# A change to a kernel

A Trainium2 kernel in raw Bass. Each change is traced through the code before it is run; then its result is given, and at the end why.

## The inputs

The reference program's inputs, by name, type and shape:

~~~text
L0_attn_out: float32 [16, 512, 128]
L0_attn_W_write: float32 [128, 128]
L0_attn_W_read: float32 [128, 128]
L0_attn_decay: float32 [2]
L0_attn_log_alpha: float32 [2]
L0_ffn_router_w: float32 [8, 128]
L0_ffn_w1: float32 [8, 256, 128]
L0_ffn_b1: float32 [8, 256]
L0_ffn_w2: float32 [8, 128, 256]
L0_ffn_b2: float32 [8, 128]
L0_c: float32 [16, 128]
L0_wmod: float32 [128, 768]
~~~

## The kernel

This version passes the check below. Parts that the changes do not touch are left out, as marked.

~~~python
from contextlib import ExitStack
import concourse.bass as bass
from concourse import mybir
F32 = mybir.dt.float32
F32R = mybir.dt.float32r
U32 = mybir.dt.uint32
ALU = mybir.AluOpType
ACT = mybir.ActivationFunctionType
P = 128
EPS = 1e-5
GATE_FLOOR = 0.25
E_CONST = 2.718281828459045
SA, CA, GA, SB, CB, GB = range(6)
HALVES = 2
class Batch:
    def __init__(self, pair, k=0):
        self.n = pair * 2 + k
        self.par = k % 2
        self.half = pair + k // 2
    def next(self):
        later = Batch(0, 0)
        later.n, later.par, later.half = self.n + 1, 1 - self.par, self.half + self.par
        return later
def wait(engine, semaphore, value):
    if isinstance(value, int) and value <= 0:
        return
    engine.wait_ge(semaphore, value)
def stand_alone(engine, passed):
    engine.sem_inc(passed, 1)
def adaln_retention_moe(nc, x, w_write, w_read, decay, log_alpha, router_w, w1, b1, w2, b2, c, wmod, out):
    B, T, D = x.shape
    H = decay.shape[0]
    DH = D // H
    E, F = b1.shape
    NC = T // P
    NM = 6
    EH = E * HALVES
    assert D == P and F == HALVES * P and T == 512 and H == 2 and EH == 16 and B % 2 == 0
    LAST = (B - 4) // 2
    PIECES = 4
    EP = E // PIECES
    combine_dram = nc.dram_tensor("combine_rows", [2, NC, E, P], F32, kind="Internal").ap()
    with ExitStack() as ctx:
        def sb(name, shape, dt=F32):
            return ctx.enter_context(nc.sbuf_tensor(name, shape, dt))
        def psum(name, shape):
            return ctx.enter_context(nc.psum_tensor(name, shape, F32))
        def sem(name):
            return ctx.enter_context(nc.semaphore(name))
        ident = sb("ident", [P, P])
        ones = sb("ones", [P, P])
        minus_half = sb("minus_half", [P, 4])
# ... lines 53 to 66 left out
        dtmp = sb("dtmp", [P, 4, 3])
        gelu_warm = sb("gelu_warm", [P, 3])
        loggam = sb("loggam", [P, 3])
        chunk_decay = sb("chunk_decay", [P, 1])
        c_sb = sb("c_sb", [B, P])
# ... lines 72 to 132 left out
        ps_mid = [psum(f"ps_mid{i}", [P, T]) for i in range(2)]
        ps_y = [psum(f"ps_y{i}", [P, T]) for i in range(2)]
        bank0 = psum("bank0", [P, T])
        bank1 = psum("bank1", [P, T])
        bank2 = psum("bank2", [P, T])
        bank3 = psum("bank3", [P, T])
        N_SMALL = 5
        N_DECAY = 1 + 2 * H
# ... lines 141 to 163 left out
        def chunks(ap):
            return ap.rearrange("p (c d) -> p c d", d=P)
# ... lines 166 to 180 left out
        weights_turned = sem("weights_turned")
        weights_hi = sem("weights_hi")
# ... lines 183 to 195 left out
        ln_moments = [sem(f"ln_moments{i}") for i in range(2)]
        scores_masked = sem("scores_masked")
        wk_scaled = sem("wk_scaled")
        updates_masked = sem("updates_masked")
        states_ready = sem("states_ready")
        z_ready = sem("z_ready")
        x1_ready = sem("x1_ready")
        h2_lo_ready = sem("h2_lo_ready")
        logits_copied = sem("logits_copied")
        router_step = sem("router_step")
        dve_passed = sem("dve_passed")
        sp_passed = sem("sp_passed")
        gap_ready = sem("gap_ready")
        hot_scaled = sem("hot_scaled")
        combine_ready = sem("combine_ready")
        g_lo_ready = sem("g_lo_ready")
        y_weighted = sem("y_weighted")
        f_scaled = sem("f_scaled")
        out_ready = sem("out_ready")
        eps_added = [sem(f"eps_added{i}") for i in range(2)]
        rstd_ready = [sem(f"rstd_ready{i}") for i in range(2)]
        normalized = [sem(f"normalized{i}") for i in range(2)]
        pool_passed = sem("pool_passed")
        rk_scaled = sem("rk_scaled")
        ga_h_ready = sem("ga_h_ready")
        gap_exp_ready = sem("gap_exp_ready")
        y_added = sem("y_added")
        ROUTER_STEPS = 7
        START = 12
        PREPARE = ({12: (0,), 13: (1,), 15: (2,)}, {4: (3, 4), 5: (5, 6), 6: (7,)})
        def first(a):
            return isinstance(a.n, int) and a.n == 0
        def blocks_of(q):
            hi, lo = (w1_hi, w1_lo) if q < 4 else (w2_hi, w2_lo)
            es = slice(4 * (q % 4), 4 * (q % 4) + 4)
            return (ps_mid + ps_y)[q % 4], hi[:, es, :], lo[:, es, :]
        def run_slots(engine, slot):
            slot(None, None, Batch(0, 0), None, PREPARE[0])
            slot(None, Batch(0, 0), Batch(0, 1), None, PREPARE[1])
            slot(Batch(0, 0), Batch(0, 1), Batch(0, 2), None)
            for k in (1, 2):
                slot(Batch(0, k), Batch(0, k + 1), Batch(0, k + 2), Batch(0, k - 1))
            with engine.Fori(1, LAST, 1) as pair:
                for k in (1, 2):
                    slot(Batch(pair, k), Batch(pair, k + 1), Batch(pair, k + 2), Batch(pair, k - 1))
            slot(Batch(LAST, 1), Batch(LAST, 2), Batch(LAST, 3), Batch(LAST, 0))
            slot(Batch(LAST, 2), Batch(LAST, 3), None, Batch(LAST, 1))
            slot(Batch(LAST, 3), None, None, Batch(LAST, 2))
            slot(None, None, None, Batch(LAST, 3))
        with nc.Block() as block:
            @block.sync
            def _(sp):
                sp.dma_start(c_sb[:], c).then_inc(s_c, 16)
                sp.dma_start(chunks(x_in[:, 0, :]), x_rows[0]).then_inc(x_loaded[0], 16)
                sp.dma_start(wmod_sb[:], wmod).then_inc(s_wmod, 16)
                sp.dma_start(decay_all[:], decay.partition_broadcast(P)).then_inc(s_decay, 16)
                for h in range(H):
                    rows = slice(h * DH, (h + 1) * DH)
                    sp.dma_start(decay_row[rows, :], decay[h:h + 1].partition_broadcast(DH)).then_inc(s_decay, 16)
                    sp.dma_start(alpha_row[rows, :], log_alpha[h:h + 1].partition_broadcast(DH)).then_inc(s_decay, 16)
                for dst, src in ((ww_sb, w_write), (wr_sb, w_read), (rw_sb, router_w), (b2_sb, b2)):
                    sp.dma_start(dst[:], src).then_inc(s_small, 16)
                sp.dma_start(b1_sb[:], b1.rearrange("e (a f) -> (e a) f", a=HALVES)).then_inc(s_small, 16)
                sp.dma_start(chunks(x_in[:, 1, :]), x_rows[1]).then_inc(x_loaded[1], 16)
                for q in range(4):
                    es = slice(4 * q, 4 * q + 4)
                    sp.dma_start(w1_raw[:, es, :],
                                 w1.rearrange("e (a f) h -> f (e a) h", a=HALVES)[:, es, :]).then_inc(w1_loaded, 16)
                for q in range(4):
                    es = slice(2 * q, 2 * q + 2)
                    sp.dma_start(w2_raw[:, es, :], w2.rearrange("e h f -> h e f")[:, es, :]).then_inc(w2_loaded, 16)
                def hold(semaphore, value):
                    wait(sp, semaphore, value)
                    stand_alone(sp, sp_passed)
                def load_x(a):
                    hold(x1_ready, a.n - 1)
                    sp.dma_start(chunks(x_in[:, a.par, :]), x_rows[a.n]).then_inc(x_loaded[a.par], 16)
                def store(f):
                    hold(out_ready, f.n + 1)
                    sp.dma_start(out_rows[f.n], chunks(out_sb[:, f.par, :])).then_inc(out_stored[f.par], 16)
                def spread_combine(a):
                    hold(combine_copied, a.n + 1)
                    for j in range(PIECES):
                        hold(combine_loaded[a.par][j], 16 * a.half)
                    sp.dma_start(combine_dram[a.par].rearrange("c e t -> (c e) t"),
                                 combine_t[:]).then_inc(combine_stored, 16)
                    hold(combine_stored, 16 * (a.n + 1))
                    hold(y_weighted, E * (a.n - 1))
                    for j in range(PIECES):
                        es = slice(j * EP, (j + 1) * EP)
                        sp.dma_start(combine_all[:, a.par, :, es, :],
                                     combine_dram[a.par, :, es, :].partition_broadcast(P)).then_inc(
                                         combine_loaded[a.par][j], 16)
                def slot(b, late, early, f, prepare={}):
                    if f is not None:
                        store(f)
                    if isinstance(late, Batch) and early is not None and not (isinstance(early.n, int) and early.n == B - 1):
                        load_x(early.next())
                    if late is not None:
                        spread_combine(late)
                run_slots(sp, slot)
                for i in range(2):
                    sp.wait_ge(out_stored[i], 16 * (B // 2))
            @block.tensor
            def _(pe):
                mm, turn = nc.tensor.matmul, nc.tensor.transpose
                def w1_block(m, k):
                    if k == 0:
                        if first(m):
                            pe.wait_ge(weights_lo, 8)
                        pe.wait_ge(h2_hi_ready, m.n + 1)
                        pe.wait_ge(h2_lo_ready, m.n + 1)
                    wait(pe, g_hi_ready, EH * m.n + k - 1)
                    dst = ps_mid[k % 2][:]
                    mm(dst, w1_hi[:, k, :], h2_hi[:, m.par, :], start=True, stop=False)
                    mm(dst, w1_hi[:, k, :], h2_lo[:, m.par, :], start=False, stop=False)
                    mm(dst, w1_lo[:, k, :], h2_hi[:, m.par, :], start=False, stop=True).then_inc(mid_ready, 1)
                def w2_block(b, k):
                    e = k // 2
                    if k % 2 == 0:
                        wait(pe, y_weighted, E * b.n + e - 1)
                    pe.wait_ge(g_lo_ready, EH * b.n + k + 1)
                    dst = ps_y[e % 2][:]
                    mm(dst, w2_hi[:, k, :], g_hi[:, k % 4, :], start=(k % 2 == 0), stop=False)
                    mm(dst, w2_hi[:, k, :], g_lo[:, k % 4, :], start=False, stop=False)
                    mm(dst, w2_lo[:, k, :], g_hi[:, k % 4, :], start=False, stop=(k % 2 == 1)).then_inc(y_parts, 1)
                def turn_four(dst, src, done):
                    for i in range(NC):
                        last = turn(dst[:, i * P:(i + 1) * P], src[:, i * P:(i + 1) * P], ident[:])
                    last.then_inc(done, 1)
                def turn_xhat(a):
                    pe.wait_ge(normalized[0], a.n + 1)
                    wait(pe, z_ready, a.n)
                    turn_four(bank0, xhat[:, 0, :], xhat_turned)
                def turn_ffn(f, late):
                    pe.wait_ge(f_scaled, f.n + 1)
                    if late is not None:
                        pe.wait_ge(values_copied, late.n + 1)
                    else:
                        pe.wait_ge(logits_copied, B)
                    turn_four(bank1, f_t, ffn_turned)
                def scores(a):
                    pe.wait_ge(h_ready, a.n + 1)
                    if first(a):
                        pe.wait_ge(small_ready, 1)
                    wait(pe, h2_hi_ready, a.n)
                    wait(pe, reads_copied, a.n)
                    for i in range(NC):
                        for h in range(H):
                            rows = slice(h * DH, (h + 1) * DH)
                            last = mm([bank2, bank3][h][:, i * P:(i + 1) * P], h_t[rows, i * P:(i + 1) * P],
                                      h_t[rows, i * P + 1:(i + 1) * P + 1], start=True, stop=True)
                    last.then_inc(scores_ready, 1)
                    for i in range(NC - 1):
                        last = turn(bank0[:, i * P:(i + 1) * P], h_t[:, i * P:(i + 1) * P], ident[:])
                    last.then_inc(wk_turned, 1)
                def values(a):
                    wait(pe, logits_copied, a.n)
                    for i in range(NC):
                        last = mm(bank1[:, i * P:(i + 1) * P], h_t[:, i * P + 1:(i + 1) * P + 1], wwt[:],
                                  start=True, stop=True)
                    last.then_inc(values_ready, 1)
                def updates(a):
                    pe.wait_ge(wk_scaled, a.n + 1)
                    pe.wait_ge(values_copied, a.n + 1)
                    pe.wait_ge(scores_masked, a.n + 1)
                    for i in range(NC - 1):
                        last = mm(bank2[:, i * P:(i + 1) * P], wk_g[:, i * P:(i + 1) * P], v_sb[:, i * P:(i + 1) * P],
                                  start=True, stop=True)
                    last.then_inc(updates_ready, 1)
                def reads(a):
                    pe.wait_ge(states_ready, 2 * (a.n + 1))
                    wait(pe, combine_copied, a.n)
                    pe.wait_ge(rk_scaled, a.n + 1)
                    for i in range(NC):
                        cols = slice(i * P, (i + 1) * P)
                        if i:
                            mm(bank3[:, cols], state[:, i - 1, :], rk_g[:, (i - 1) * P:i * P], start=True, stop=False)
                        for h in range(H):
                            last = mm(bank3[h * DH:(h + 1) * DH, cols], v_sb[:, i * P + h * DH:i * P + (h + 1) * DH],
                                      kept[:, h, cols], start=(i == 0), stop=True)
                    last.then_inc(reads_ready, 1)
                def mix(a):
                    pe.wait_ge(reads_copied, a.n + 1)
                    mm(bank0[:], wrt[:], r_t[:], start=True, stop=True).then_inc(mixed_ready, 1)
                def turn_z(a):
                    pe.wait_ge(z_ready, a.n + 1)
                    wait(pe, out_ready, a.n - 1)
                    turn_four(bank1, z_t, z_turned)
                def turn_xhat2(a):
                    pe.wait_ge(normalized[1], a.n + 1)
                    turn_four(bank2, xhat[:, 1, :], xhat2_turned)
                def router(a):
                    pe.wait_ge(h2_ready, a.n + 1)
                    for i in range(NC):
                        last = mm(bank1[:, i * E:(i + 1) * E], h2[:, i * P:(i + 1) * P], rwt[:], start=True, stop=True)
                    last.then_inc(logits_ready, 1)
                def turn_combine(a, early):
                    pe.wait_ge(combine_ready, a.n + 1)
                    if early is not None:
                        pe.wait_ge(scores_masked, early.n + 1)
                    turn(bank3[0:NC * E, 0:P], combine[:].rearrange("p c e -> p (c e)"),
                         ident[:]).then_inc(combine_turned, 1)
                def turn_weights(q):
                    bank, _, _ = blocks_of(q)
                    pe.wait_ge(w1_loaded if q < 4 else w2_loaded, 64)
                    wait(pe, weights_lo, q - 3)
                    for j in range(4):
                        eh = 4 * (q % 4) + j
                        src = w1_raw[:, eh, :] if q < 4 else w2_raw[:, eh // 2, (eh % 2) * P:(eh % 2 + 1) * P]
                        last = turn(bank[:, j * P:(j + 1) * P], src, ident[:])
                    last.then_inc(weights_turned, 1)
                early_parts = {10: turn_xhat, 12: scores, 13: values}
                late_parts = {1: reads, 2: mix, 4: turn_z, 9: turn_xhat2, 11: router}
                def slot(b, late, early, f, prepare={}):
                    for k in range(EH):
                        if b is not None and k + 2 < EH:
                            w1_block(b, k + 2)
                        elif late is not None and b is not None and k + 2 >= EH:
                            w1_block(late, k + 2 - EH)
                        elif late is not None and b is None and k == START:
                            w1_block(late, 0)
                            w1_block(late, 1)
                        if late is not None and k in late_parts:
                            late_parts[k](late)
                        if early is not None and k in early_parts:
                            early_parts[k](early)
                        for q in prepare.get(k, ()):
                            turn_weights(q)
                        if late is not None and k == 14:
                            turn_combine(late, early)
                        if f is not None and k == 3:
                            turn_ffn(f, late)
                        if b is not None:
                            w2_block(b, k)
                        if early is not None and k == 15:
                            updates(early)
                pe.wait_ge(s_pool, 2)
                pe.wait_ge(silu_ready, 1)
                nc.tensor.transpose(bank3[:, NM * B:(NM + 1) * B], silu_c[:, 3, :], ident[0:B, 0:B]).then_inc(s_turn, 1)
                pe.wait_ge(s_wmod, 16)
                pe.wait_ge(silu_copied, 1)
                for j in range(NM):
                    last = nc.tensor.matmul(bank3[:, j * B:(j + 1) * B], wmod_sb[:, j * P:(j + 1) * P], silu_ct[:],
                                            start=True, stop=True)
                last.then_inc(s_turn, 1)
                pe.wait_ge(s_small, 16 * N_SMALL)
                nc.tensor.transpose(bank2[:, 0:P], ww_sb[:], ident[:])
                nc.tensor.transpose(bank2[:, P:2 * P], wr_sb[:], ident[:])
                nc.tensor.transpose(bank2[:, 256:256 + E], rw_sb[:], ident[0:E, 0:E])
                nc.tensor.transpose(bank2[:, 272:272 + EH], b1_sb[:], ident[0:EH, 0:EH])
                nc.tensor.transpose(bank2[:, 288:288 + E], b2_sb[:], ident[0:E, 0:E]).then_inc(s_turn, 1)
                run_slots(pe, slot)
            @block.scalar
            def _(act):
                def hidden(m, k):
                    s = EH * m.n + k
                    act.wait_ge(mid_ready, s + 1)
                    wait(act, g_lo_ready, s - 3)
                    nc.scalar.activation(g[:, k % 4, :], ps_mid[k % 2][:], ACT.Gelu,
                                         bias=b1t[:, k:k + 1]).then_inc(g_ready, 1)
                    wait(act, y_parts, s - 3)
                    nc.scalar.activation(g_hi[:, k % 4, :], ps_mid[k % 2][:], ACT.Gelu,
                                         bias=b1t[:, k:k + 1]).then_inc(g_hi_ready, 1)
                def modulated_h(a):
                    act.wait_ge(xhat_turned, a.n + 1)
                    act.wait_ge(cur_ready, a.n + 1)
                    wait(act, values_ready, a.n)
                    wait(act, rk_scaled, a.n)
                    wait(act, ga_h_ready, a.n)
                    nc.scalar.activation(h_t[:, 1:1 + T], bank0[:], ACT.Identity, bias=cur[:, a.par, SA:SA + 1],
                                         scale=cur[:, a.par, CA:CA + 1]).then_inc(h_ready, 1)
                    if first(a):
                        decay_powers()
                def decay_powers():
                    act.wait_ge(log_gamma_ready, 1)
                    act.wait_ge(lag_clipped, 1)
                    for h in range(H):
                        nc.scalar.activation(mask[:, h, :], lag[:], ACT.Exp, scale=loggam[:, h:h + 1]).then_inc(mask_powers, 1)
                    act.wait_ge(s_pool, 4)
                    for h in range(H):
                        nc.scalar.activation(wk_decay[:, :, h * DH:(h + 1) * DH],
                                             back[:].rearrange("p (a b) -> p a b", a=3), ACT.Exp,
                                             scale=loggam[:, h:h + 1])
                    nc.scalar.activation(rk_decay[:], steps[:], ACT.Exp, scale=loggam[:, H:H + 1])
                    nc.scalar.activation(chunk_decay[:], loggam[:, H:H + 1], ACT.Exp,
                                         scale=float(P)).then_inc(powers_ready, 1)
                def copy_values(a):
                    act.wait_ge(values_ready, a.n + 1)
                    wait(act, reads_ready, a.n)
                    nc.scalar.activation(v_sb[:], bank1[:], ACT.Copy).then_inc(values_copied, 1)
                def copy_reads(a):
                    act.wait_ge(reads_ready, a.n + 1)
                    wait(act, mixed_ready, a.n)
                    nc.scalar.activation(r_t[:], bank3[:], ACT.Copy).then_inc(reads_copied, 1)
                def modulated_h2(a):
                    act.wait_ge(xhat2_turned, a.n + 1)
                    wait(act, logits_ready, a.n)
                    wait(act, h2_lo_ready, a.n)
                    bias, scale = cur[:, a.par, SB:SB + 1], cur[:, a.par, CB:CB + 1]
                    nc.scalar.activation(h2[:], bank2[:], ACT.Identity, bias=bias, scale=scale).then_inc(h2_ready, 1)
                    wait(act, mid_ready, EH * (a.n - 1))
                    nc.scalar.activation(h2_hi[:, a.par, :], bank2[:], ACT.Identity, bias=bias,
                                         scale=scale).then_inc(h2_hi_ready, 1)
                def copy_combine(a):
                    act.wait_ge(combine_turned, a.n + 1)
                    wait(act, combine_stored, 16 * a.n)
                    nc.scalar.activation(combine_t[:], bank3[0:NC * E, 0:P], ACT.Copy).then_inc(combine_copied, 1)
                def weights_high(q):
                    bank, hi, _ = blocks_of(q)
                    act.wait_ge(weights_turned, q + 1)
                    nc.scalar.activation(hi, chunks(bank[:]), ACT.Copy).then_inc(weights_hi, 1)
                early_parts = {10: modulated_h, 13: copy_values}
                late_parts = {1: copy_reads, 9: modulated_h2, 14: copy_combine}
                def slot(b, late, early, f, prepare={}):
                    for k in range(EH):
                        if b is not None and k + 2 < EH:
                            hidden(b, k + 2)
                        elif late is not None and b is not None and k + 2 >= EH:
                            hidden(late, k + 2 - EH)
                        elif late is not None and b is None and k == START:
                            nc.scalar.activation(gelu_warm[:], loggam[:], ACT.Gelu)
                            hidden(late, 0)
                            hidden(late, 1)
                        if late is not None and k in late_parts:
                            late_parts[k](late)
                        if early is not None and k in early_parts:
                            early_parts[k](early)
                        for q in prepare.get(k, ()):
                            weights_high(q)
                act.wait_ge(s_c, 16)
                nc.scalar.activation(silu_c[:, 0, :], c_sb[:], ACT.Exp, scale=-1.0).then_inc(exp_c_ready, 1)
                act.wait_ge(s_decay, 16 * N_DECAY)
                nc.scalar.activation(dtmp[:, 0, 0:H], decay_all[:], ACT.Exp, scale=-1.0)
                nc.scalar.activation(dtmp[:, 0, H:H + 1], decay_row[:], ACT.Exp, scale=-1.0)
                nc.scalar.activation(alpha_row[:], alpha_row[:], ACT.Exp).then_inc(exp_decay_ready, 1)
                act.wait_ge(gamma_ready, 1)
                nc.scalar.activation(loggam[:], dtmp[:, 2, :], ACT.Ln).then_inc(log_gamma_ready, 1)
                run_slots(act, slot)
            @block.vector
            def _(dve):
                tt, ts, stt = nc.vector.tensor_tensor, nc.vector.tensor_scalar, nc.vector.scalar_tensor_tensor
                def split(m, k):
                    s = EH * m.n + k
                    dve.wait_ge(g_hi_ready, s + 1)
                    wait(dve, y_parts, s - 3)
                    tt(g_lo[:, k % 4, :], g[:, k % 4, :], g_hi[:, k % 4, :].bitcast(F32),
                       ALU.subtract).then_inc(g_lo_ready, 1)
                def weigh(b, e):
                    dve.wait_ge(y_parts, EH * b.n + 2 * e + 2)
                    if e % EP == 0:
                        dve.wait_ge(combine_loaded[b.par][e // EP], 16 * (b.half + 1))
                    wait(dve, y_added, (E - 1) * b.n + {0: -1, 1: 0, 2: 1}.get(e, e - 2))
                    stt(out=chunks(y_w[:, e % 2, :]), in0=chunks(ps_y[e % 2][:]), scalar=b2t[:, e:e + 1],
                        in1=combine_all[:, b.par, :, e, :], op0=ALU.add, op1=ALU.mult).then_inc(y_weighted, 1)
                def statistics(a, which, src):
                    for i in range(NC):
                        last = nc.vector.bn_stats(stats[:, which, i, :], src[:, i * P:(i + 1) * P])
                    last.then_inc(ln_stats[which], 1)
                def aggregate(a, which):
                    dve.wait_ge(ln_stats[which], a.n + 1)
                    wait(dve, normalized[which], a.n)
                    stand_alone(dve, dve_passed)
                    for i in range(NC):
                        last = nc.vector.bn_aggr(moments[:, which, i, :], stats[:, which, i, :])
                    last.then_inc(ln_moments[which], 1)
                def start(a):
                    dve.wait_ge(x_loaded[a.par], 16 * (a.half + 1))
                    statistics(a, 0, x_in[:, a.par, :])
                    aggregate(a, 0)
                def pick_modulation(a):
                    if first(a):
                        modulation()
                    wait(dve, z_ready, a.n - 1)
                    nc.vector.tensor_copy(cur[:, a.par, :], mods[:, a.n, :]).then_inc(cur_ready, 1)
                    if first(a):
                        small_weights()
                def mask_scores(a):
                    dve.wait_ge(scores_ready, a.n + 1)
                    if first(a):
                        dve.wait_ge(s_mask, H)
                        dve.wait_ge(powers_ready, 1)
                    wait(dve, reads_ready, a.n)
                    tt(kept[:, 0, :], bank2[:], mask[:, 0, :], ALU.mult)
                    tt(kept[:, 1, :], bank3[:], mask[:, 1, :], ALU.mult).then_inc(scores_masked, 1)
                def scale_wk(a):
                    dve.wait_ge(wk_turned, a.n + 1)
                    wait(dve, updates_ready, a.n)
                    tt(chunks(wk_g[:]), chunks(bank0[:, 0:3 * P]), wk_decay[:], ALU.mult).then_inc(wk_scaled, 1)
                def states(a):
                    dve.wait_ge(updates_ready, a.n + 1)
                    wait(dve, reads_ready, a.n)
                    tt(state[:], chunks(bank2[:, 0:3 * P]), same_head[:], ALU.mult).then_inc(updates_masked, 1)
                    dve.wait_ge(updates_masked, a.n + 1)
                    for i in (1, 2):
                        stt(out=state[:, i, :], in0=state[:, i - 1, :], scalar=chunk_decay[:], in1=state[:, i, :],
                            op0=ALU.mult, op1=ALU.add).then_inc(states_ready, 1)
                        dve.wait_ge(states_ready, 2 * a.n + i)
                def gate_mixed(a):
                    dve.wait_ge(mixed_ready, a.n + 1)
                    dve.wait_ge(ga_h_ready, a.n + 1)
                    wait(dve, z_turned, a.n)
                    stt(out=z_t[:], in0=bank0[:], scalar=cur[:, a.par, GA:GA + 1], in1=ga_h[:], op0=ALU.mult,
                        op1=ALU.add).then_inc(z_ready, 1)
                def residual(a):
                    dve.wait_ge(z_turned, a.n + 1)
                    tt(x1[:, a.par, :], x_in[:, a.par, :], bank1[:], ALU.add).then_inc(x1_ready, 1)
                    dve.wait_ge(x1_ready, a.n + 1)
                    statistics(a, 1, x1[:, a.par, :])
                def aggregate_x1(a):
                    aggregate(a, 1)
# ... lines 607 to 619 left out
                def route_indices(a):
                    done = ROUTER_STEPS * a.n
                    for i in range(NC):
                        last = nc.vector.max_index(top_idx[:, i, :], top_val[:, i, :], logits[:, i, :])
                    last.then_inc(router_step, 1)
                    dve.wait_ge(router_step, done + 2)
                    nc.vector.tensor_copy(top_f[:], top_idx[:, :, 0:2]).then_inc(router_step, 1)
                    dve.wait_ge(router_step, done + 3)
                    for j in range(2):
                        last = tt(hot[:, j, :, :], expert_ids[:], top_f[:, :, j:j + 1].to_broadcast([P, NC, E]), ALU.is_equal)
                    last.then_inc(router_step, 1)
# ... lines 631 to 646 left out
                def scale_ffn(f):
                    dve.wait_ge(y_added, (E - 1) * (f.n + 1))
                    ts(f_t[:], y_sum[:], mods[:, f.n, GB:GB + 1], None, ALU.mult).then_inc(f_scaled, 1)
                def finish(f):
                    dve.wait_ge(ffn_turned, f.n + 1)
                    wait(dve, out_stored[f.par], 16 * f.half)
                    tt(out_sb[:, f.par, :], x1[:, f.par, :], bank1[:], ALU.add).then_inc(out_ready, 1)
                def modulation():
                    dve.wait_ge(s_turn, 2)
                    nc.vector.tensor_copy(mods[:].rearrange("p b j -> p j b"),
                                          bank3[:, 0:NM * B].rearrange("p (j b) -> p j b", j=NM)).then_inc(s_dve0, 1)
                    dve.wait_ge(s_dve0, 5)
                    for j in (CA, CB):
# ... lines 660 to 662 left out
                        nc.vector.tensor_scalar(gate_tmp[:, i, 0, :], mods[:, :, j], -1.0, None, ALU.mult)
                        last = nc.vector.tensor_scalar(gate_tmp[:, i, 1, :], mods[:, :, j], 0.0, 2.0, ALU.is_ge, ALU.mult)
                    last.then_inc(s_dve0, 1)
                    dve.wait_ge(s_dve0, 6)
                    for i, j in gates:
                        last = nc.vector.tensor_tensor(gate_tmp[:, i, 2, :], gate_tmp[:, i, 0, :], mods[:, :, j], ALU.max)
                    last.then_inc(s_dve0, 1)
                    dve.wait_ge(s_dve0, 7)
                    for i, j in gates:
                        last = nc.vector.tensor_scalar(gate_tmp[:, i, 3, :], gate_tmp[:, i, 2, :], GATE_FLOOR, None, ALU.max)
                    last.then_inc(s_dve0, 1)
                    dve.wait_ge(s_dve0, 8)
                    for i, j in gates:
                        last = nc.vector.scalar_tensor_tensor(out=mods[:, :, j], in0=gate_tmp[:, i, 1, :], scalar=-1.0,
                                                              in1=gate_tmp[:, i, 3, :], op0=ALU.add, op1=ALU.mult)
                    last.then_inc(s_dve0, 1)
                    dve.wait_ge(s_dve0, 9)
                def small_weights():
                    dve.wait_ge(s_turn, 3)
                    nc.vector.tensor_copy(wwt[:], bank2[:, 0:P])
                    nc.vector.tensor_scalar(wrt[:], bank2[:, P:2 * P], alpha_row[:], None, ALU.mult)
                    nc.vector.tensor_copy(rwt[:], bank2[:, 256:256 + E])
                    nc.vector.tensor_copy(b1t[:], bank2[:, 272:272 + EH])
                    nc.vector.tensor_copy(b2t[:], bank2[:, 288:288 + E]).then_inc(small_ready, 1)
                def weights_low(q):
                    bank, hi, lo = blocks_of(q)
                    dve.wait_ge(weights_hi, q + 1)
                    tt(lo, chunks(bank[:]), hi.bitcast(F32), ALU.subtract).then_inc(weights_lo, 1)
                early_parts = {1: start, 9: pick_modulation, 13: mask_scores, 14: scale_wk, 15: states}
                late_parts = {2: gate_mixed, 4: residual, 5: aggregate_x1, 11: route, 12: route_indices, 13: route_end}
                def slot(b, late, early, f, prepare={}):
                    for k in range(EH):
                        if b is not None and k + 1 < EH:
                            split(b, k + 1)
                        elif late is not None and k + 1 == EH:
                            split(late, 0)
                        if f is not None and k == 0:
                            weigh(f, E - 1)
                        if b is not None and k % 2 == 0 and k:
                            weigh(b, k // 2 - 1)
                        if f is not None and k == 2:
                            scale_ffn(f)
                        if late is not None and k in late_parts:
                            late_parts[k](late)
                        if early is not None and k in early_parts and not (k == 1 and first(early)):
                            early_parts[k](early)
                        if f is not None and k == 3:
                            finish(f)
                        for q in prepare.get(k, ()):
                            weights_low(q)
                nc.vector.memset(h_t[:, 0:1], 0.0)
                nc.vector.memset(same_head[:], 0.0).then_inc(s_dve0, 1)
                dve.wait_ge(s_dve0, 1)
                for h in range(H):
                    nc.vector.memset(same_head[h * DH:(h + 1) * DH, :, h * DH:(h + 1) * DH], 1.0)
                dve.wait_ge(exp_c_ready, 1)
                nc.vector.tensor_scalar(silu_c[:, 1, :], silu_c[:, 0, :], 1.0, None, ALU.add).then_inc(s_dve0, 1)
                dve.wait_ge(s_dve0, 2)
                nc.vector.reciprocal(silu_c[:, 2, :], silu_c[:, 1, :]).then_inc(s_dve0, 1)
                dve.wait_ge(s_dve0, 3)
                nc.vector.tensor_tensor(silu_c[:, 3, :], silu_c[:, 2, :], c_sb[:], ALU.mult).then_inc(silu_ready, 1)
                start(Batch(0, 0))
                dve.wait_ge(s_turn, 1)
                nc.vector.tensor_copy(silu_ct[:], bank3[:, NM * B:(NM + 1) * B]).then_inc(silu_copied, 1)
                dve.wait_ge(exp_decay_ready, 1)
                nc.vector.tensor_scalar(dtmp[:, 1, :], dtmp[:, 0, :], 1.0, None, ALU.add).then_inc(s_dve0, 1)
# ... lines 729 to 731 left out
                nc.vector.tensor_scalar(lag[:], lag[:], 0.0, None, ALU.max).then_inc(lag_clipped, 1)
                run_slots(dve, slot)
            @block.gpsimd
            def _(pool):
# ... lines 736 to 751 left out
                def split_h2(a):
                    pool.wait_ge(h2_hi_ready, a.n + 1)
                    wait(pool, mid_ready, EH * (a.n - 1))
                    nc.gpsimd.tensor_tensor(h2_lo[:, a.par, :], h2[:], h2_hi[:, a.par, :].bitcast(F32),
                                            ALU.subtract).then_inc(h2_lo_ready, 1)
                def triangle():
                    for h in range(H):
                        pool.wait_ge(mask_powers, h + 1)
                        nc.gpsimd.affine_select(out=mask[:, h, :], in_=mask[:, h, :], compare_op=ALU.is_gt, fill=0.0,
                                                base=0, pattern=[[0, NC], [1, P]], channel_multiplier=-1).then_inc(s_mask, 1)
                def scale_h(a):
                    pool.wait_ge(h_ready, a.n + 1)
                    if first(a):
                        triangle()
                        pool.wait_ge(powers_ready, 1)
                    wait(pool, reads_ready, a.n)
                    wait(pool, z_ready, a.n)
                    nc.gpsimd.tensor_tensor(rk_g[:], h_t[:, 1 + P:1 + T], rk_decay[:], ALU.mult).then_inc(rk_scaled, 1)
                    nc.gpsimd.tensor_scalar(ga_h[:], h_t[:, 1:1 + T], cur[:, a.par, GA:GA + 1], 0.0, ALU.mult,
                                            ALU.add).then_inc(ga_h_ready, 1)
                def exp_gap(a):
                    pool.wait_ge(gap_ready, a.n + 1)
                    wait(pool, combine_ready, a.n)
                    nc.gpsimd.tensor_tensor(gap_exp[:], e_base[:], gap[:], ALU.pow).then_inc(gap_exp_ready, 1)
                def add_y(b, e):
                    n = (E - 1) * b.n + e
                    pool.wait_ge(y_weighted, E * b.n + e + 1)
                    if e == 1:
                        wait(pool, f_scaled, b.n)
                        nc.gpsimd.tensor_tensor(y_sum[:], y_w[:, 0, :], y_w[:, 1, :], ALU.add).then_inc(y_added, 1)
                    else:
                        pool.wait_ge(y_added, n - 1)
                        nc.gpsimd.tensor_tensor(y_sum[:], y_sum[:], y_w[:, e % 2, :], ALU.add).then_inc(y_added, 1)
                def slot(b, late, early, f, prepare={}):
                    for k in range(EH):
                        if f is not None and k == 0:
                            add_y(f, E - 1)
                        if b is not None and k % 2 == 0 and k >= 4:
                            add_y(b, k // 2 - 1)
                        if early is not None and k == 1:
                            normalize(early, 0, x_in[:, early.par, :], xhat_turned)
                        if late is not None and k == 5:
                            normalize(late, 1, x1[:, late.par, :], xhat2_turned)
                        if late is not None and k == 9:
                            split_h2(late)
                        if late is not None and k == 11:
                            exp_gap(late)
                        if early is not None and k == 11:
                            scale_h(early)
                nc.gpsimd.memset(ones[:], 1.0).then_inc(s_pool, 1)
                nc.gpsimd.memset(minus_half[:], -0.5)
                nc.gpsimd.memset(eps_tile[:], EPS)
                nc.gpsimd.memset(zeros[:], 0.0)
                nc.gpsimd.memset(e_base[:], E_CONST)
                pool.wait_ge(s_pool, 1)
                nc.gpsimd.affine_select(out=ident[:], in_=ones[:], compare_op=ALU.is_equal, fill=0.0, base=0,
                                        pattern=[[-1, P]], channel_multiplier=1).then_inc(s_pool, 1)
                nc.gpsimd.iota(lag[:], pattern=[[0, NC], [1, P]], base=-1, channel_multiplier=-1,
                               allow_small_or_imprecise_dtypes=True).then_inc(s_pool, 1)
                nc.gpsimd.iota(steps[:], pattern=[[0, 3], [1, P]], base=0, channel_multiplier=0,
                               allow_small_or_imprecise_dtypes=True)
                nc.gpsimd.iota(back[:], pattern=[[0, 3 * DH]], base=P - 1, channel_multiplier=-1,
                               allow_small_or_imprecise_dtypes=True)
                nc.gpsimd.iota(expert_ids[:], pattern=[[0, NC], [1, E]], base=0, channel_multiplier=0,
                               allow_small_or_imprecise_dtypes=True).then_inc(s_pool, 1)
                pool.wait_ge(s_pool, 4)
                run_slots(pool, slot)
_INS = ["L0_attn_out", "L0_attn_W_write", "L0_attn_W_read", "L0_attn_decay", "L0_attn_log_alpha",
        "L0_ffn_router_w", "L0_ffn_w1", "L0_ffn_b1", "L0_ffn_w2", "L0_ffn_b2", "L0_c", "L0_wmod"]
def kernel(**inputs):
# ... lines 822 to 826 left out
    for name in _INS:
        a = np.ascontiguousarray(inputs[name])
        arrays[f"in_{name}"] = a
        args.append(nc.dram_tensor(f"in_{name}", a.shape, mybir.dt.from_np(a.dtype), kind="ExternalInput").ap())
    shape = inputs["L0_attn_out"].shape
    out = nc.dram_tensor("out_0", shape, F32, kind="ExternalOutput").ap()
# ... lines 833 to 836 left out
~~~

## The check

Each version is built for the chip and then run in the instruction-level simulator with its race detector on. The run must end, and the outputs must be finite and agree with the reference within bounds. A version can fail by a data race, a semaphore race, a deadlock, NaN or inf, wrong values, a read of memory that it has not written, or a refusal by the build. The simulator fills memory that was never written with NaN and refuses most reads of bytes that still belong to an earlier tile.

## Change 1, to the kernel above

~~~diff
--- before.py
+++ after.py
@@ -223,6 +223,8 @@
         ROUTER_STEPS = 7
         START = 12
         PREPARE = ({12: (0,), 13: (1,), 15: (2,)}, {4: (3, 4), 5: (5, 6), 6: (7,)})
+        BUSY_FIRST, BUSY_MODULATION = 8, 4
+        BUSY = ({13: 0, 15: 4}, {1: 6, 2: 5, 6: 8, 11: 4})
         def first(a):
             return isinstance(a.n, int) and a.n == 0
         def blocks_of(q):
@@ -230,8 +232,8 @@
             es = slice(4 * (q % 4), 4 * (q % 4) + 4)
             return (ps_mid + ps_y)[q % 4], hi[:, es, :], lo[:, es, :]
         def run_slots(engine, slot):
-            slot(None, None, Batch(0, 0), None, PREPARE[0])
-            slot(None, Batch(0, 0), Batch(0, 1), None, PREPARE[1])
+            slot(None, None, Batch(0, 0), None, PREPARE[0], BUSY[0])
+            slot(None, Batch(0, 0), Batch(0, 1), None, PREPARE[1], BUSY[1])
             slot(Batch(0, 0), Batch(0, 1), Batch(0, 2), None)
             for k in (1, 2):
                 slot(Batch(0, k), Batch(0, k + 1), Batch(0, k + 2), Batch(0, k - 1))
@@ -286,7 +288,7 @@
                         sp.dma_start(combine_all[:, a.par, :, es, :],
                                      combine_dram[a.par, :, es, :].partition_broadcast(P)).then_inc(
                                          combine_loaded[a.par][j], 16)
-                def slot(b, late, early, f, prepare={}):
+                def slot(b, late, early, f, prepare={}, busy={}):
                     if f is not None:
                         store(f)
                     if isinstance(late, Batch) and early is not None and not (isinstance(early.n, int) and early.n == B - 1):
@@ -319,6 +321,9 @@
                     mm(dst, w2_hi[:, k, :], g_hi[:, k % 4, :], start=(k % 2 == 0), stop=False)
                     mm(dst, w2_hi[:, k, :], g_lo[:, k % 4, :], start=False, stop=False)
                     mm(dst, w2_lo[:, k, :], g_hi[:, k % 4, :], start=False, stop=(k % 2 == 1)).then_inc(y_parts, 1)
+                def keep_busy(n, bank=ps_y[1]):
+                    for _ in range(n):
+                        mm(bank[:, 0:P], ident[:], ident[:], start=True, stop=True)
                 def turn_four(dst, src, done):
                     for i in range(NC):
                         last = turn(dst[:, i * P:(i + 1) * P], src[:, i * P:(i + 1) * P], ident[:])
@@ -407,7 +412,7 @@
                     last.then_inc(weights_turned, 1)
                 early_parts = {10: turn_xhat, 12: scores, 13: values}
                 late_parts = {1: reads, 2: mix, 4: turn_z, 9: turn_xhat2, 11: router}
-                def slot(b, late, early, f, prepare={}):
+                def slot(b, late, early, f, prepare={}, busy={}):
                     for k in range(EH):
                         if b is not None and k + 2 < EH:
                             w1_block(b, k + 2)
@@ -422,6 +427,7 @@
                             early_parts[k](early)
                         for q in prepare.get(k, ()):
                             turn_weights(q)
+                        keep_busy(busy.get(k, 0), ps_y[1] if late is None or k < 2 else bank3)
                         if late is not None and k == 14:
                             turn_combine(late, early)
                         if f is not None and k == 3:
@@ -431,6 +437,7 @@
                         if early is not None and k == 15:
                             updates(early)
                 pe.wait_ge(s_pool, 2)
+                keep_busy(BUSY_FIRST)
                 pe.wait_ge(silu_ready, 1)
                 nc.tensor.transpose(bank3[:, NM * B:(NM + 1) * B], silu_c[:, 3, :], ident[0:B, 0:B]).then_inc(s_turn, 1)
                 pe.wait_ge(s_wmod, 16)
@@ -439,6 +446,7 @@
                     last = nc.tensor.matmul(bank3[:, j * B:(j + 1) * B], wmod_sb[:, j * P:(j + 1) * P], silu_ct[:],
                                             start=True, stop=True)
                 last.then_inc(s_turn, 1)
+                keep_busy(BUSY_MODULATION)
                 pe.wait_ge(s_small, 16 * N_SMALL)
                 nc.tensor.transpose(bank2[:, 0:P], ww_sb[:], ident[:])
                 nc.tensor.transpose(bank2[:, P:2 * P], wr_sb[:], ident[:])
@@ -488,6 +496,8 @@
                     act.wait_ge(reads_ready, a.n + 1)
                     wait(act, mixed_ready, a.n)
                     nc.scalar.activation(r_t[:], bank3[:], ACT.Copy).then_inc(reads_copied, 1)
+                    if first(a):
+                        load_gelu()
                 def modulated_h2(a):
                     act.wait_ge(xhat2_turned, a.n + 1)
                     wait(act, logits_ready, a.n)
@@ -497,6 +507,8 @@
                     wait(act, mid_ready, EH * (a.n - 1))
                     nc.scalar.activation(h2_hi[:, a.par, :], bank2[:], ACT.Identity, bias=bias,
                                          scale=scale).then_inc(h2_hi_ready, 1)
+                def load_gelu():
+                    nc.scalar.activation(gelu_warm[:], loggam[:], ACT.Gelu)
                 def copy_combine(a):
                     act.wait_ge(combine_turned, a.n + 1)
                     wait(act, combine_stored, 16 * a.n)
@@ -507,14 +519,13 @@
                     nc.scalar.activation(hi, chunks(bank[:]), ACT.Copy).then_inc(weights_hi, 1)
                 early_parts = {10: modulated_h, 13: copy_values}
                 late_parts = {1: copy_reads, 9: modulated_h2, 14: copy_combine}
-                def slot(b, late, early, f, prepare={}):
+                def slot(b, late, early, f, prepare={}, busy={}):
                     for k in range(EH):
                         if b is not None and k + 2 < EH:
                             hidden(b, k + 2)
                         elif late is not None and b is not None and k + 2 >= EH:
                             hidden(late, k + 2 - EH)
                         elif late is not None and b is None and k == START:
-                            nc.scalar.activation(gelu_warm[:], loggam[:], ACT.Gelu)
                             hidden(late, 0)
                             hidden(late, 1)
                         if late is not None and k in late_parts:
@@ -690,7 +701,7 @@
                     tt(lo, chunks(bank[:]), hi.bitcast(F32), ALU.subtract).then_inc(weights_lo, 1)
                 early_parts = {1: start, 9: pick_modulation, 13: mask_scores, 14: scale_wk, 15: states}
                 late_parts = {2: gate_mixed, 4: residual, 5: aggregate_x1, 11: route, 12: route_indices, 13: route_end}
-                def slot(b, late, early, f, prepare={}):
+                def slot(b, late, early, f, prepare={}, busy={}):
                     for k in range(EH):
                         if b is not None and k + 1 < EH:
                             split(b, k + 1)
@@ -782,7 +793,7 @@
                     else:
                         pool.wait_ge(y_added, n - 1)
                         nc.gpsimd.tensor_tensor(y_sum[:], y_sum[:], y_w[:, e % 2, :], ALU.add).then_inc(y_added, 1)
-                def slot(b, late, early, f, prepare={}):
+                def slot(b, late, early, f, prepare={}, busy={}):
                     for k in range(EH):
                         if f is not None and k == 0:
                             add_y(f, E - 1)
~~~

### Trace

**Step 1. The diff, hunk by hunk.**
- Constants: adds `BUSY_FIRST, BUSY_MODULATION = 8, 4` and `BUSY`, two dicts from k to a matmul count.
- `run_slots`: the first two calls pass a sixth argument, `BUSY[0]` and `BUSY[1]`.
- sync `slot`: gains `busy={}`.
- tensor: new `keep_busy(n, bank=ps_y[1])`, n matmuls of `ident` by `ident` into `bank[:, 0:P]`, with no increment.
- tensor `slot`: gains `busy={}` and a call after `turn_weights`, into `ps_y[1]` or `bank3`.
- tensor prologue: `keep_busy(8)` after `s_pool >= 2`; `keep_busy(4)` after the modulation matmuls.
- scalar: `copy_reads` calls `load_gelu()` when `first(a)`; the new `load_gelu` writes `gelu_warm` from `loggam`.
- scalar `slot`: gains `busy={}` and loses the inline Gelu at `k == START`.
- vector and gpsimd `slot`: gain `busy={}`.

**Step 2. Do all five callbacks take six arguments?** `slot(None, None, Batch(0, 0), None, PREPARE[0], BUSY[0])` is called for sp, pe, act, dve and pool. All five signatures now read `prepare={}, busy={}`. Later calls pass four arguments and get an empty dict, so `busy.get(k, 0)` is 0 and `range(0)` emits nothing. No busy matmul lands inside the `Fori`.

**Step 3. Is the new matmul legal?** `ident` is `sb("ident", [P, P])`, F32, in SBUF, used as both stationary and moving operand. The output is 128 partitions by 128 fp32 columns, 512 bytes inside one 2 KiB bank, in PSUM. Both operands are the same dtype. Eight PSUM tensors of 2 KiB per partition fill the eight banks exactly as before; nothing is allocated.

**Step 4. Is `ident` written before the first busy matmul?** Pool increments `s_pool` to 1 on `ones`, waits for 1, then issues `affine_select(out=ident[:]...)` with the second increment. The next increment, on `iota(lag)`, is later on the same queue. Could that one stand in for the second? Each Pool instruction completes when all eight cores have signalled, and each core takes its own work in order, so the later instruction cannot complete before the earlier one. PE has `pe.wait_ge(s_pool, 2)` directly before `keep_busy(BUSY_FIRST)`, and no printed line writes `ident` afterwards.

**Step 5. Prologue into `ps_y[1]`.** Eight, then four matmuls write columns 0..127 of `ps_y[1]`. Who else touches that bank this early? The printed users are `turn_weights(3)` and `(7)`, their `weights_high`/`weights_low`, `w2_block`, and `weigh`. `modulation` and `small_weights` read `bank3` and `bank2`. The increments of `s_turn` stay attached: 1 on the silu transpose, 2 on the last modulation matmul, 3 on the b2 transpose. The busy matmuls carry none, so the counts hold.

**Step 6. Slot 0 (late None, early batch 0).** k=13 emits 0. k=15 emits 4, and `late is None` selects `ps_y[1]`. `PREPARE[0]` turns q=0, 1, 2 into `ps_mid[0]`, `ps_mid[1]`, `ps_y[0]`. So q=2 at k=15, which ACT and DVE go on reading, is in `ps_y[0]`, a different bank. `updates(0)` follows and writes `bank2`. No overlap here.

**Step 7. Slot 1, k=1: six into `ps_y[1]`.** The test `k < 2` selects `ps_y[1]`. `turn_weights(3)` comes at k=4 on the same PE queue; its readers wait for `weights_turned >= 4`. The Trainium skill's PSUM page states that matmuls start and complete in program order, so the turned data lands after the identity data and covers all four 128-column ranges. q=7 at k=6 reuses `ps_y[1]` after `wait(pe, weights_lo, 4)`, and the k=6 busy call does not go there: late is set and k is 6, so it picks `bank3`. Had it gone to `ps_y[1]` it would have overwritten q=7; the selector prevents that.

**Step 8. Slot 1, k=2: five into `bank3`.** Is ACT still copying `bank3` for `r_t`? At k=1 `reads(0)` writes `bank3`; ACT waits `reads_ready >= 1`, copies with `activation(r_t[:], bank3[:], ...)` and increments `reads_copied` on completion. At k=2 the PE order is `late_parts[2]`, which is `mix`, then `keep_busy`. `mix(0)` begins with `pe.wait_ge(reads_copied, 1)`, so the busy writes follow the finished read.

The other earlier reader, `mask_scores(0)`, reads `bank3` before `scores_masked` reaches 1. `updates(0)` waited for that in slot 0, and that wait precedes these writes on PE. The modulation reads come before `cur_ready`, hence before `h_ready` and `scores(0)`.

**Step 9. Slot 1, k=6 and k=11.** Between k=2 and k=12, does anything read `bank3`? At k=4 `turn_z` writes `bank1`, at k=9 `turn_xhat2` writes `bank2`, at k=10 `turn_xhat` writes `bank0`, at k=11 `router` writes `bank1`. ACT's `modulated_h2` reads `bank2` and its `modulated_h` reads `bank0`. No printed reader of `bank3` remains in that window. `route`'s body is partly left out, so its reads are not claimed.

At k=12 `scores(1)` writes all four column ranges of `bank3` with `start=True`, after the four busy matmuls of k=11. Those are full-array and `scores` for h=1 uses rows 64..127. The page warns about different row tiles in one bank at the same time. A 128-row matmul holds those same row groups, so it is not a disjoint concurrent tile, and completion stays in program order. `mask_scores(1)` waits for `scores_ready >= 2`, so it sees scores. At k=14 there is no busy entry, and `turn_combine` waits for `scores_masked >= 2`.

**Step 10. Accumulation bits.** `start=True` clears the bank's bits on every quadrant that the matmul writes, here all 128 partitions. Is a group open in either bank? `reads(0)` issued its last `stop=True` before k=2, and `w2_block` needs `b`, which is None in slots 0 and 1. No partial sum can lose its bits, and later groups begin with `start=True`.

**Step 11. ACT move.** `load_gelu` is defined after `copy_reads` in the same function and runs only through `run_slots`, so the name is bound. It fires for n=0 only; in the `Fori`, `a.n` is not an int. Its input `loggam` was written by the Ln that increments `log_gamma_ready`, and `decay_powers` in slot 0 waited for that on ACT. The removed call sat in the same slot at k=12, also once. It had no wait or increment, so nothing is orphaned. `copy_reads` incremented `reads_copied` already, so the extra activation blocks nobody in a cycle. No Exp follows in printed ACT code, and Identity and Copy do not change the results.

**Step 12. Weighing.** No increment or wait value changed, no memory was added, and every busy write is to a bank whose earlier readers PE has waited for and whose later use rewrites it. The riskiest access is the `bank3` write at slot 1, k=2, closed by `pe.wait_ge(reads_copied, a.n + 1)` in `mix`. The forecast is that the version passes.

Verdict before the run: it passes the check (chance of passing: 95 in 100).

### Result

The version passed the check.

## Why change 1 passed

A near version failed with a data race:

~~~text
PsumBankConflict: PSUM bank conflict (core 0): Activation READ(ps_y1) and the earlier PE WRITE(ps_y1) both use PSUM bank 3, partitions 0-31, and nothing orders them: the earlier instruction is PE instruction #117 and engine Activation is only synchronized with PE instructions through #109.
Prior Instruction I-452 :  PE Matmult out=[dt.float32@ps_y1_set:[[512, 128], [1, 128]]] in=[dt.float32@ident_set:[[128, 128], [1, 128]], dt.float32@ident_set:[[128, 128], [1, 128]]] start_tensor_calc=True stop_tensor_calc=True tile_size=(128, 128) tile_position=(0, 0) 
[cut]
~~~

From that version to this one:

~~~diff
--- before.py
+++ after.py
@@ -322,7 +322,7 @@
                     mm(dst, w2_hi[:, k, :], g_lo[:, k % 4, :], start=False, stop=False)
                     mm(dst, w2_lo[:, k, :], g_hi[:, k % 4, :], start=False, stop=(k % 2 == 1)).then_inc(y_parts, 1)
-                def keep_busy(n):
+                def keep_busy(n, bank=ps_y[1]):
                     for _ in range(n):
-                        mm(ps_y[1][:, 0:P], ident[:], ident[:], start=True, stop=True)
+                        mm(bank[:, 0:P], ident[:], ident[:], start=True, stop=True)
                 def turn_four(dst, src, done):
                     for i in range(NC):
@@ -428,5 +428,5 @@
                         for q in prepare.get(k, ()):
                             turn_weights(q)
-                        keep_busy(busy.get(k, 0))
+                        keep_busy(busy.get(k, 0), ps_y[1] if late is None or k < 2 else bank3)
                         if late is not None and k == 14:
                             turn_combine(late, early)
~~~

The place most easily broken is slot 1 at k=6. There `turn_weights(7)` writes `ps_y[1]` and increments `weights_turned`, and ACT's `weights_high(7)` then reads that bank, followed by DVE's `weights_low(7)`. The eight busy matmuls come right after on PE with no wait. The line that keeps this right is `keep_busy(busy.get(k, 0), ps_y[1] if late is None or k < 2 else bank3)`: late is set and k is 6, so they go to `bank3`.

In the near version `keep_busy` always wrote `ps_y[1][:, 0:P]`. Its message shows an Activation READ of `ps_y1` against an earlier PE Matmult of `ident` by `ident`, in PSUM bank 3, unordered. The read is `weights_high(7)`: counting the matmuls and transposes that PE issues, #109 is the last turn of `turn_weights(7)`, which ACT waits for, and the eight busy matmuls of k=6 are #110 to #117.

The rule, from the message and the PSUM skill page, is that two engines on one bank and quadrant must be ordered, whatever the columns. In `bank3` the order comes from `pe.wait_ge(reads_copied, a.n + 1)` in `mix`, issued before the k=2 matmuls, and `scores_masked`, awaited in `updates(0)`. The next reader waits for `scores_ready`.

On a chip. No chip run of this version is shown, and a pass in the simulator leaves that open.

The trace in hindsight. Steps 7 and 8 decided it: the selector keeps k=6 off `ps_y[1]`, and `mix` waits for `reads_copied` before the `bank3` writes. Step 7's "would have overwritten q=7" matches the near version's failing bank, though the checker reported the bank conflict. Step 9's "A 128-row matmul holds those same row groups, so it is not a disjoint concurrent tile" holds: the h=0 and h=1 matmuls of `scores` go to `bank2` and `bank3`, and the full-array busy matmul overlaps the rows 64..127 that h=1 uses. Step 9 declined to claim `route`'s unseen reads; the pass settles that doubt for the simulator only.

To carry over. When dummy matmuls are added to a PE stream, check for each call which engine may still be reading the chosen PSUM bank and which PE wait before the call orders that read, since a conflict is counted per bank and quadrant and not per column.
